# A change to a kernel

A Trainium2 kernel in Tile for eight cores. Each change is traced through the code before it is run; then its result is given, and at the end why.

## The inputs

From the reference program:

~~~python
kernel_name = 'mk_perceiver_d1_seqx_r4_9c2898'
~~~

The reference program's inputs, by name, type and shape, before any split over the cores:

~~~text
x: bfloat16 [16, 64, 1024]
ctx_4096: bfloat16 [16, 1024, 1024]
L0_xattn_x1_scale: bfloat16 [1]
L0_xattn_x1_zp: bfloat16 [1]
L0_xattn_x2_scale: bfloat16 [1]
L0_xattn_x2_zp: bfloat16 [1]
L0_attn_Wqkv: bfloat16 [1024, 1088]
L0_attn_Wo: bfloat16 [1024, 1024]
L0_ffn_weight: bfloat16 [1024, 1024]
L0_ffn_bias: bfloat16 [1024]
L0_ffn_gate_w: bfloat16 [8, 1024]
L0_ffn_in_channel_scale: bfloat16 [8, 1024]
L0_ffn_out_channel_scale: bfloat16 [8, 1024]
~~~

## The kernel

This version passes the check below.

~~~python
import numpy as np
import ml_dtypes
import concourse.tile as tile
from concourse import mybir
from concourse.libnrt import PhysicalAddress, get_dma_mask_from_physical, logical_to_physical_core_id
F32 = mybir.dt.float32
BF = mybir.dt.bfloat16
HF = mybir.dt.float16
ALU = mybir.AluOpType
ACT = mybir.ActivationFunctionType
AX = mybir.AxisListType
ENG = mybir.EngineType
NEG = -1e30
EPS = 1e-5
MAGIC = 1024.0
def input_shard_spec():
    ax = ("core_a", "core_b", "hbm")
    return {"x": (ax, None, None), "ctx_4096": (ax, None, None), "L0_ffn_weight": (ax, None)}
def _consts():
    bf = ml_dtypes.bfloat16
    r = np.arange(64)
    mB = np.where(r[None, :] > r[:, None], NEG, 0.0)
    slopes = 2.0 ** (-0.25 * (np.arange(32) + 1.0))
    def pad(m):
        o = np.zeros((128, m.shape[1]))
        o[:m.shape[0]] = m
        return o
    dd = np.concatenate([np.eye(64), np.eye(64)], axis=1)
    bl = np.concatenate([dd, np.ones((3, 128))])
    tl = np.concatenate([dd, np.tile(np.tile(r, 2)[None, :], (3, 1))])
    bones = np.kron(np.eye(2), np.ones((64, 64)))
    main = np.concatenate([np.eye(128), pad(mB), pad(mB.T), pad(bl), pad(tl), bones, dd.T], axis=1).astype(bf)
    def split3(v):
        v = v.astype(np.float64)
        hi = v.astype(bf)
        r1 = v - hi.astype(np.float64)
        lo = r1.astype(bf)
        return np.stack([hi, lo, (r1 - lo.astype(np.float64)).astype(bf)])
    order = [hb * 4 + j for j in range(4) for hb in range(8)]
    sB = split3((slopes[order][:, None] * r[None, :]).reshape(-1))
    sT = split3(np.repeat(slopes[order], 64))
    rows = np.concatenate([sB, sT], axis=1).astype(bf)
    return main, rows
def kernel(tc, ins, outs):
    nc = tc.nc
    V, S, G, T = nc.vector, nc.scalar, nc.gpsimd, nc.tensor
    out = outs[0]
    x_d, ctx_d = ins["x"], ins["ctx_4096"]
    wqkv_d, wo_d = ins["L0_attn_Wqkv"], ins["L0_attn_Wo"]
    w_d, bias_d, gw_d = ins["L0_ffn_weight"], ins["L0_ffn_bias"], ins["L0_ffn_gate_w"]
    ics_d, ocs_d = ins["L0_ffn_in_channel_scale"], ins["L0_ffn_out_channel_scale"]
    main_np, rows_np = _consts()
    main_d = nc.inline_tensor(main_np, name="k_main")
    rows_d = nc.inline_tensor(rows_np, name="k_rows")
    with tc.tile_pool(name="sb", bufs=1) as sb, \
         tc.tile_pool(name="ps", bufs=1, space=tile.bass.MemoryType.PSUM) as ps:
        def bank(i, shape, dt=F32):
            return ps.tile(shape, dt, tag=f"bank{i}", name=f"bank{i}")
        def st(shape, dt, name):
            return sb.tile(shape, dt, name=name)
        S.preload_act_table_set("natural_log_exp_and_others")
        def load(q, o, i):
            return q.dma_start(out=o, in_=i)
        x_sb = st([128, 1024], BF, "x_sb")
        sc = st([128, 4], BF, "sc")
        main = st([128, 704], BF, "main")
        wsh = st([128, 1024], BF, "wsh")
        wqkv = st([128, 8, 1088], BF, "wqkv")
        wo = st([128, 8, 1024], BF, "wo")
        bias = st([128, 1024], BF, "bias")
        NCH, CW = 4, 256
        ctx = [st([128, 2, 8, CW], BF, f"ctx{c}") for c in range(NCH)]
        snames = ["L0_xattn_x1_scale", "L0_xattn_x1_zp", "L0_xattn_x2_scale", "L0_xattn_x2_zp"]
        pieces = [(c, k0, b) for c in range(NCH) for k0 in (0, 4) for b in range(2)]
        def load_piece(c, k0, b):
            load(nc.sync, ctx[c][:, b, k0:k0 + 4],
                 ctx_d[b, k0 * 128:(k0 + 4) * 128, c * CW:(c + 1) * CW].rearrange("(kt p) n -> p kt n", p=128))
        load(nc.sync, x_sb[:], x_d[:, :, :].rearrange("b s d -> (b s) d"))
        load(nc.gpsimd, sc[:, 1:2], ins[snames[1]][:].partition_broadcast(128))
        for i in (2, 3, 0):
            load(nc.scalar, sc[:, i:i + 1], ins[snames[i]][:].partition_broadcast(128))
        for p in pieces:
            load_piece(*p)
        for i in range(2):
            load(nc.sync, wqkv[:, 2 * i:2 * i + 2], wqkv_d[i * 256:(i + 1) * 256, :].rearrange("(kt p) n -> p kt n", p=128))
        load(nc.sync, wsh[:], w_d[:, :])
        woS = st([128, 1024], BF, "woS")
        pid = nc.sync.partition_id()
        load(nc.sync, woS[:], wo_d[:, :].rearrange("(g blk d) n -> blk g d n", g=4, blk=8)[tile.bass.ds(pid, 1)].rearrange("a g d n -> (a g) d n"))
        for i in range(2, 4):
            load(nc.sync, wqkv[:, 2 * i:2 * i + 2], wqkv_d[i * 256:(i + 1) * 256, :].rearrange("(kt p) n -> p kt n", p=128))
        wo_v = wo_d[:, :].rearrange("(g blk d) n -> g d blk n", g=4, blk=8)
        for g in range(4):
            load(nc.sync, wo[g * 32:(g + 1) * 32], wo_v[g])
        load(nc.sync, bias[:], bias_d[:].partition_broadcast(128))
        cB = st([67, 32, 64], BF, "cB")
        cT = st([67, 32, 64], BF, "cT")
        load(nc.gpsimd, main[:, 0:128], main_d[:, 0:128])
        load(nc.gpsimd, main[:, 128:704], main_d[:, 128:704])
        load(nc.gpsimd, cB[64:67].rearrange("p a b -> p (a b)"), rows_d[:, 0:2048])
        load(nc.gpsimd, cT[64:67].rearrange("p a b -> p (a b)"), rows_d[:, 2048:4096])
        gw = st([8, 1024], BF, "gw")
        load(nc.gpsimd, gw[:], gw_d[:, :])
        ics = st([8, 1024], BF, "ics")
        load(nc.gpsimd, ics[:], ics_d[:, :])
        ocs = st([8, 1024], BF, "ocs")
        load(nc.gpsimd, ocs[:], ocs_d[:, :])
        ident = main[:, 0:128]
        blh = main[0:67, 256:384]
        tlh = main[0:67, 384:512]
        bones = main[:, 512:640]
        dd = main[:, 640:704]
        epst = st([128, 1], F32, "epst")
        vz = st([128, 2, 33], BF, "vz")
        scf = st([128, 4], F32, "scf")
        s1, z1, s2, z2 = (scf[:, i:i + 1] for i in range(4))
        der = st([128, 8], F32, "der")
        inv1, inv2, zm1, zm2, s12, nsz = (der[:, i:i + 1] for i in range(6))
        bn1 = st([128, 2, 6], F32, "bn1")
        bn2 = st([128, 4, 6], F32, "bn2")
        mv1 = st([128, 2], F32, "mv1")
        mv2 = st([128, 2], F32, "mv2")
        lr1 = st([128, 2], F32, "lr1")
        lr2 = st([128, 2], F32, "lr2")
        ab = st([128, 2], F32, "ab")
        qa = st([128, 1024], HF, "qa")
        q1c = st([128, 1024], HF, "q1c")
        rs = st([128, 2], F32, "rs")
        identh = st([128, 128], HF, "identh")
        q1T = st([128, 8, 128], HF, "q1T")
        xb = st([128, 1024], F32, "xb")
        x1 = st([128, 1024], F32, "x1")
        gwT = st([128, 8, 8], BF, "gwT")
        wmine = st([128, 1024], BF, "wmine")
        wall = st([128, 8, 1024], BF, "wall")
        wbmine = st([128, 16], BF, "wbmine")
        wball = st([128, 8, 16], BF, "wball")
        every = st([128, 8, 1024], BF, "every")
        mine = st([128, 1024], BF, "mine")
        xn = st([128, 1024], BF, "xn2")
        xT = st([128, 8, 128], BF, "xT2")
        dvar = st([128, 128], F32, "dvar")
        r2b = st([128, 128], F32, "r2b")
        ones32 = st([128, 128], F32, "ones32")
        wk4 = st([128, 8, 4, 32], BF, "wk4")
        qT = st([128, 8, 128], BF, "qT")
        kT = st([128, 128], BF, "kT")
        nm = st([128, 32], F32, "nm")
        dg = st([128, 4, 8, 64], BF, "dg")
        PT = st([128, 4, 8, 64], BF, "PT")
        rd = st([128, 4, 8], F32, "rd")
        av = st([128, 4, 8, 32], BF, "av")
        aT = st([128, 8, 128], BF, "aT")
        wbf = st([128, 1], F32, "wbf")
        x1m = st([128, 1024], BF, "x1m")
        onesb = st([128, 1], BF, "onesb")
        def rstd(lr, var, **kw):
            S.activation(lr[:, 0:1], var, ACT.Ln, bias=epst[:], **kw)
            S.activation(lr[:, 1:2], lr[:, 0:1], ACT.Exp, scale=-0.5)
            return lr[:, 1:2]
        def qscale(i, eng, lo=0, hi=4):
            c, k0, b = pieces[i]
            raw = ctx[c][:, b, k0 + lo:k0 + hi]
            if eng is not S:
                eng.tensor_scalar(raw.bitcast(HF), raw, inv2, zm2, ALU.mult, ALU.add)
            else:
                S.activation(raw.bitcast(HF), raw, ACT.Identity, bias=zm2, scale=inv2)
        def qclip(i, eng, lo=0, hi=4):
            c, k0, b = pieces[i]
            qf = ctx[c][:, b, k0 + lo:k0 + hi].bitcast(HF)
            eng.tensor_scalar(qf, qf, MAGIC, MAGIC + 255.0, ALU.max, ALU.min)
        def filler(n, o):
            for _ in range(n):
                T.matmul(o, lhsT=ident, rhs=main[:, 0:256], start=True, stop=True, skip_group_check=True)
        def s1_mm(c, k0):
            for kt in range(k0, k0 + 4):
                for b in range(2):
                    T.matmul(acc[c][b * 64:(b + 1) * 64], lhsT=q1T[:, kt, b * 64:(b + 1) * 64], rhs=ctx[c][:, b, kt].bitcast(HF),
                             start=kt == 0, stop=kt == 7)
        def evac1(c):
            sl = slice(c * CW, (c + 1) * CW)
            V.scalar_tensor_tensor(x1[:, sl], acc[c][:], s12, xb[:, sl], ALU.mult, ALU.add)
        def stats1(c):
            V.bn_stats(bn2[:, c], x1[:, c * CW:(c + 1) * CW])
        with tc.manual_schedule(engines={ENG.PE, ENG.Activation, ENG.DVE}), \
             tc.collective(replica_groups=[list(range(8))], shared_outs=[wball[:], wall[:], every[:]], sems=6) as cc:
            with tc.manual_schedule(engines={ENG.Pool}):
                V.memset(epst[:], EPS)
                G.memset(onesb[:], 1.0)
                G.memset(ones32[:], 1.0)
                V.memset(vz[:], 0.0)
                V.memset(vz[0:64, 0, 32:33], 1.0)
                V.memset(vz[64:128, 1, 32:33], 1.0)
                for i in range(2):
                    V.bn_stats(bn1[:, i], x_sb[:, i * 512:(i + 1) * 512])
                V.bn_aggr(mv1[:], bn1[:])
                m1, r1 = mv1[:, 0:1], rstd(lr1, mv1[:, 1:2])
                V.tensor_copy(scf[:, 2:4], sc[:, 2:4])
                V.reciprocal(inv2, s2)
                V.tensor_scalar(zm2, z2, MAGIC, None, ALU.add)
                qscale(0, V)
                qscale(1, S)
                V.tensor_copy(scf[:, 0:2], sc[:, 0:2])
                V.reciprocal(inv1, s1)
                V.tensor_scalar(zm1, z1, MAGIC, None, ALU.add)
                qclip(0, V)
                V.tensor_tensor(ab[:, 0:1], r1, inv1, ALU.mult)
                V.tensor_tensor(s12, s1, s2, ALU.mult)
                V.scalar_tensor_tensor(ab[:, 1:2], ab[:, 0:1], m1, zm1, ALU.mult, ALU.subtract)
                V.scalar_tensor_tensor(nsz, s12, -1.0, zm2, ALU.mult, ALU.mult)
                V.tensor_scalar(qa[:], x_sb[:], ab[:, 0:1], ab[:, 1:2], ALU.mult, ALU.subtract)
                qscale(2, S)
                qscale(3, G)
                V.tensor_copy(identh[:], ident)
                V.tensor_scalar(qa[:], qa[:], MAGIC, MAGIC + 255.0, ALU.max, ALU.min)
                qclip(1, V)
                V.tensor_scalar(q1c[:], qa[:], zm1, None, ALU.subtract)
                fb = bank(7, [128, 256])
                for _ in range(21):
                    T.matmul(fb[:, 0:128], lhsT=ident, rhs=ident, start=True, stop=True, skip_group_check=True)
                qt = bank(4, [128, 8, 128], HF)
                for kt in range(8):
                    T.transpose(qt[:, kt], q1c[:, kt * 128:(kt + 1) * 128], identh[:])
                filler(4, fb[:])
                qscale(4, V)
                qclip(2, V)
                qscale(5, S)
                qscale(6, S)
                qclip(4, V)
                V.tensor_copy(q1T[:, 0:4], qt[:, 0:4])
                V.tensor_copy(q1T[:, 4:8], qt[:, 4:8])
                ones = st([128, 1], HF, "ones")
                G.memset(ones[:], 1.0)
                onef = st([128, 1], F32, "onef")
                G.memset(onef[:], 1.0)
                rsp = bank(5, [128, 1])
                acc = [bank(c, [128, CW]) for c in range(NCH)]
                qclip(3, V)
                qscale(7, G)
                s1_mm(0, 0)
                for kt in range(8):
                    T.matmul(rsp[:], lhsT=q1T[:, kt], rhs=ones[:], start=kt == 0, stop=kt == 7)
                filler(2, fb[:])
                qclip(5, V)
                qscale(8, V)
                V.tensor_tensor(rs[:, 1:2], rsp[:], nsz, ALU.mult)
                for c in range(4):
                    sl = slice(c * 256, c * 256 + 256)
                    G.tensor_scalar(xb[:, sl], x_sb[:, sl], onef[:], rs[:, 1:2], ALU.mult, ALU.add)
                s1_mm(0, 4)
                filler(1, fb[:])
                qscale(9, S)
                qclip(8, V)
                qclip(6, V)
                qclip(7, V)
                s1_mm(1, 0)
                filler(1, fb[:])
                qscale(10, S)
                evac1(0)
                qclip(9, V)
                stats1(0)
                s1_mm(1, 4)
                filler(2, fb[:])
                qscale(11, G)
                qscale(12, S)
                qscale(13, S)
                evac1(1)
                qclip(10, V)
                stats1(1)
                s1_mm(2, 0)
                filler(1, fb[:])
                qclip(11, V)
                s1_mm(2, 4)
                filler(3, fb[:])
                tpg = bank(6, [128, 8, 8], BF)
                for kt in range(8):
                    T.transpose(tpg[:, kt], gw[:, kt * 128:(kt + 1) * 128], ident[0:8, 0:8])
                qscale(14, V)
                qclip(12, V)
                qclip(14, V)
                qclip(13, V)
                s1_mm(3, 0)
                qscale(15, S, 0, 2)
                S.copy(gwT[:], tpg[:])
                qscale(15, V, 2, 4)
                qclip(15, V, 0, 2)
                qclip(15, V, 2, 4)
                evac1(2)
                stats1(2)
                s1_mm(3, 4)
                evac1(3)
                stats1(3)
                G.tensor_copy(cB[0:64], main[0:64, 128:192].unsqueeze(1).to_broadcast([64, 32, 64]))
                G.tensor_copy(cT[0:64], main[0:64, 192:256].unsqueeze(1).to_broadcast([64, 32, 64]))
            sB = []
            def sB_const(j):
                s = bank(4 + j, [128, 8, 64])
                T.matmul(s[:], lhsT=blh, rhs=cB[:, j * 8:(j + 1) * 8], start=True, stop=False, skip_group_check=True)
                sB.append(s)
            for j in range(3):
                sB_const(j)
            kv = bank(1, [128, 512])
            filler(4, kv[:, 192:448])
            V.bn_aggr(mv2[:], bn2[:])
            m2 = mv2[:, 0:1]
            V.tensor_scalar(xn[:, 0:512], x1[:, 0:512], m2, None, ALU.subtract)
            V.tensor_scalar(xn[:, 512:1024], x1[:, 512:1024], m2, None, ALU.subtract)
            V.tensor_scalar(dvar[:], ident, mv2[:, 1:2], None, ALU.mult)
            r2 = rstd(lr2, mv2[:, 1:2])
            tpa = [bank(0, [128, 4, 128], BF), bank(2, [128, 4, 128], BF)]
            varb = bank(7, [128, 128])
            def x_T(kt):
                T.transpose(tpa[kt // 4][:, kt % 4], xn[:, kt * 128:(kt + 1) * 128], ident)
            for kt in range(8):
                x_T(kt)
            V.tensor_copy(xT[:, 0:4], tpa[0][:])
            V.tensor_copy(xT[:, 4:8], tpa[1][:])
            T.matmul(varb[:], lhsT=ones32[:], rhs=dvar[:], start=True, stop=True)
            S.activation(r2b[:], varb[:], ACT.Ln, bias=epst[:])
            S.activation(r2b[:], r2b[:], ACT.Exp, scale=-0.5)
            tpw = bank(7, [128, 8, 128], BF)
            for i in range(4):
                wk_ins = G.tensor_copy(wk4[:, 2 * i:2 * i + 2], wqkv[:, 2 * i:2 * i + 2, 1024:1056].unsqueeze(2).to_broadcast([128, 2, 4, 32]))
            qpb = [bank(2, [128, 2, 128]), bank(0, [128, 2, 128]), bank(3, [128, 4, 128])]
            qp = [(qpb[0], 0), (qpb[0], 1), (qpb[1], 0), (qpb[1], 1)] + [(qpb[2], i) for i in range(4)]
            def kv_mm(kt):
                T.matmul(kv[:, 0:128], lhsT=wk4[:, kt].rearrange("p a b -> p (a b)"), rhs=xT[:, kt], start=kt == 0, stop=kt == 7, skip_group_check=True)
                T.matmul(kv[:, 128:160], lhsT=xT[:, kt], rhs=wqkv[:, kt, 1056:1088], start=False, stop=kt == 7, skip_group_check=True)
            def q_mm(ms, kt):
                for m in ms:
                    T.matmul(qp[m][0][:, qp[m][1]], lhsT=wqkv[:, kt, m * 128:(m + 1) * 128], rhs=xT[:, kt],
                             start=kt == 0 and qp[m][1] == 0, stop=kt == 7, skip_group_check=True)
            for kt in range(8):
                q_mm((4, 5, 6, 7), kt)
                if kt == 1:
                    for ht in range(8):
                        T.transpose(tpw[:, ht], wsh[:, ht * 128:(ht + 1) * 128], ident)
                if kt >= 1:
                    kv_mm(kt - 1)
                if kt == 5:
                    q_mm((0, 1, 2, 3), 0)
                    q_mm((0, 1, 2, 3), 1)
                    sB_const(3)
            kv_mm(7)
            for ms in ((2, 3), (0, 1)):
                for kt in range(2, 8):
                    q_mm(ms, kt)
            S.activation(wmine[:, 0:1024], tpw[:].rearrange("p a b -> p (a b)"), ACT.Sign)
            S.activation(woS[:], woS[:], ACT.Identity, scale=-1.0 / 1024.0, accum_out=wbf[:])
            S.activation(wbmine[:], wbf[:].to_broadcast([128, 16]), ACT.Copy)
            inc = cc.remote_dma_broadcast_einops(
                wball[:], wbmine[:],
                remote_sem=cc.sems[0], repeat="R p f -> S p R f")
            cc.wait_inc(cc.sems[0], inc, acquire=[wball[:]])
            inc = cc.remote_dma_broadcast_einops(
                wall[:], wmine[:],
                remote_sem=cc.sems[5], repeat="R p f -> S p R f")
            cc.wait_inc(cc.sems[5], inc, acquire=[wall[:]])
            V.scalar_tensor_tensor(kT[:], kv[:, 0:128], 32.0 ** -0.5, r2b[:], ALU.mult, ALU.mult)
            for b in range(2):
                bp = slice(b * 64, (b + 1) * 64)
                S.activation(vz[bp, b, 0:32], kv[bp, 128:160], ACT.Copy, scale=r2[bp])
            for i, (h0, n) in ((2, (4, 4)), (1, (2, 2)), (0, (0, 2))):
                V.tensor_tensor(qT[:, h0:h0 + n], qpb[i][:], r2b[:].unsqueeze(1).to_broadcast([128, n, 128]), ALU.mult)
            sT = [bank(j, [128, 8, 64]) for j in range(4)]
            def sT_const(j):
                T.matmul(sT[j][:], lhsT=tlh, rhs=cT[:, j * 8:(j + 1) * 8], start=True, stop=False, skip_group_check=True)
            for hb in (4, 5, 6, 7, 2, 3, 0, 1):
                if hb == 2:
                    sT_const(3)
                for j in range(4):
                    for b in range(2):
                        jp, bq = slice(32 * j, 32 * j + 32), slice(64 * b, 64 * b + 64)
                        T.matmul(sB[j][bq, hb], lhsT=qT[jp, hb, bq], rhs=kT[jp, bq], start=False, stop=hb == 1,
                                 skip_group_check=True, tile_position=(32 * j, 64 * b))
            for j in range(3):
                sT_const(j)
            def sT_qk(j):
                for b in range(2):
                    jp, bq = slice(32 * j, 32 * j + 32), slice(64 * b, 64 * b + 64)
                    T.matmul(sT[j][bq], lhsT=kT[jp, bq], rhs=qT[jp, :, bq], start=False, stop=False,
                             skip_group_check=True, tile_position=(32 * j, 64 * b))
            pv = [None] * 4
            def vmax(j):
                V.tensor_reduce(nm[:, j * 8:(j + 1) * 8], sB[j][:], AX.X, ALU.max, negate=True)
            def diag(j, eng, h0, n):
                if eng is S:
                    for h in range(h0, h0 + n):
                        S.activation(dg[:, j, h], dd, ACT.Copy, scale=nm[:, j * 8 + h:j * 8 + h + 1])
                    return
                eng.tensor_tensor(dg[:, j, h0:h0 + n], dd.unsqueeze(1).to_broadcast([128, n, 64]),
                                  nm[:, j * 8 + h0:j * 8 + h0 + n].unsqueeze(2).to_broadcast([128, n, 64]), ALU.mult)
            def sub_max(j):
                T.matmul(sT[j][:], lhsT=bones, rhs=dg[:, j], start=False, stop=True, skip_group_check=True)
            def exp(j):
                S.activation(PT[:, j], sT[j][:], ACT.Exp)
            def PV(j):
                pv[j] = bank(4 + j, [128, 8, 33]) if j else pv4[:, 0:264].rearrange("p (a b) -> p a b", b=33)
                for hb in range(8):
                    for b in range(2):
                        T.matmul(pv[j][b * 64:(b + 1) * 64, hb], lhsT=PT[:, j, hb], rhs=vz[:, b], start=True, stop=True, skip_group_check=True)
            def norm(j):
                V.reciprocal(rd[:, j], pv[j][:, :, 32])
                V.tensor_tensor(av[:, j].rearrange("p (h g) d -> p g h d", h=2),
                                pv[j][:, :, 0:32].rearrange("p (g h) d -> p g h d", h=2),
                                rd[:, j].rearrange("p (g h) -> p g h", h=2).unsqueeze(3).to_broadcast([128, 4, 2, 32]), ALU.mult)
            def a_T(j):
                for half in range(2):
                    T.transpose(tpx[j % 2][:, 4 * half + j], av[:, j, half * 4:half * 4 + 4].rearrange("p a b -> p (a b)"), ident)
            def a_copy(j, eng):
                (S.copy if eng is S else V.tensor_copy)(aT[:, j:j + 5:4], tpx[j % 2][:, j:j + 5:4])
            def Wo(c, j, ii=(0, 1)):
                for i in ii:
                    for blk in (j, j + 4):
                        T.matmul(op_of[c, i], lhsT=wo[:, blk, (2 * c + i) * 128:(2 * c + i + 1) * 128], rhs=aT[:, blk],
                                 start=blk == 0 and (i == 0 or c == 3), stop=False, skip_group_check=True)
            def mean(j):
                for blk in (j, j + 4):
                    T.matmul(mo[:], lhsT=aT[:, blk], rhs=wball[:, blk, 0:1], start=blk == 0, stop=blk == 7)
            def x1_T(c, ii=(0, 1)):
                for i in ii:
                    T.matmul(op_of[c, i], lhsT=x1m[:, (2 * c + i) * 128:(2 * c + i + 1) * 128], rhs=ident,
                             start=False, stop=True, skip_group_check=True)
            vmax(0)
            diag(0, G, 0, 5)
            diag(0, S, 5, 3)
            for j in range(4):
                sT_qk(j)
            vmax(1)
            diag(1, G, 2, 4)
            diag(1, S, 6, 2)
            vmax(2)
            diag(1, V, 0, 2)
            vmax(3)
            diag(2, G, 4, 4)
            diag(2, V, 0, 4)
            diag(3, G, 3, 5)
            diag(3, V, 0, 3)
            pv4 = bank(4, [128, 512])
            def pf(n):
                for _ in range(n):
                    T.matmul(pv4[:, 264:512], lhsT=ident, rhs=main[:, 0:248], start=True, stop=True, skip_group_check=True)
            pf(1)
            sub_max(0)
            exp(0)
            pf(2)
            sub_max(1)
            exp(1)
            pf(2)
            PV(0)
            norm(0)
            sub_max(2)
            exp(2)
            PV(1)
            norm(1)
            sub_max(3)
            tpx = [bank(0, [128, 8, 128], BF)] * 2
            opb = [bank((4, 1, 2, 3)[c], [128, 2, 128]) for c in range(4)]
            op_of = {(c, i): opb[c][:, i] for c in range(4) for i in range(2)}
            a_T(0)
            a_copy(0, S)
            exp(3)
            PV(2)
            tpx[1] = bank(5, [128, 8, 128], BF)
            a_T(1)
            a_copy(1, V)
            norm(2)
            Wo(0, 0)
            Wo(1, 0)
            PV(3)
            norm(3)
            Wo(2, 0)
            a_T(2)
            a_copy(2, S)
            Wo(0, 1)
            a_T(3)
            a_copy(3, S)
            op7 = bank(0, [128, 128])
            op_of[3, 1] = op7[:]
            Wo(3, 0)
            Wo(1, 1)
            mo = bank(7, [128, 1])
            for j in range(3):
                mean(j)
            Wo(2, 1)
            mean(3)
            Wo(3, 1)
            cm = st([128, 1], F32, "cm")
            for j in range(4):
                mean(j)
            V.tensor_tensor(cm[:], mo[:], m2, ALU.subtract)
            for c in range(4):
                sl = slice(c * 256, c * 256 + 256)
                V.tensor_scalar(x1m[:, sl], x1[:, sl], cm[:], None, ALU.add)
            x3T = st([128, 8, 128], BF, "x3T")
            sqT = st([128, 8, 128], BF, "sqT")
            Wo(0, 2)
            Wo(0, 3)
            Wo(1, 2)
            x1_T(0)
            Wo(1, 3)
            for c in (1, 2, 3):
                if c < 3:
                    x1_T(c)
                if c < 2:
                    Wo(c + 1, 2)
                    Wo(c + 1, 3)
            for i in range(2):
                Wo(3, 2, (i,))
                Wo(3, 3, (i,))
                x1_T(3, (i,))
            lg = bank(6, [128, 8])
            ss = bank(7, [128, 1])
            def logit(c):
                for kt in (2 * c, 2 * c + 1):
                    T.matmul(lg[:], lhsT=x3T[:, kt], rhs=gwT[:, kt], start=kt == 0, stop=kt == 7)
            def sumsq(c):
                for kt in (2 * c, 2 * c + 1):
                    T.matmul(ss[:], lhsT=sqT[:, kt], rhs=onesb[:, 0:1], start=kt == 0, stop=kt == 7)
            for c in range(4):
                k2 = slice(2 * c, 2 * c + 2)
                if c == 3:
                    V.tensor_copy(x3T[:, 6], op_of[3, 0])
                    S.copy(x3T[:, 7], op_of[3, 1])
                    V.tensor_tensor(sqT[:, 6], x3T[:, 6], x3T[:, 6], ALU.mult)
                    S.activation(sqT[:, 7], x3T[:, 7], ACT.Square)
                elif c == 1:
                    V.tensor_copy(x3T[:, k2], opb[c][:])
                    V.tensor_tensor(sqT[:, k2], x3T[:, k2], x3T[:, k2], ALU.mult)
                else:
                    S.copy(x3T[:, k2], opb[c][:])
                    (V if c == 2 else G).tensor_tensor(sqT[:, k2], x3T[:, k2], x3T[:, k2], ALU.mult)
            x2t = bank(5, [128, 8, 128], BF)
            ff = bank(4, [128, 256])
            logit(0)
            logit(1)
            filler(2, ff[:])
            logit(2)
            logit(3)
            filler(1, ff[:])
            for c in range(4):
                sumsq(c)
            for kt in range(8):
                T.transpose(x2t[:, kt], x3T[:, kt], ident)
            lr3 = st([128, 2], F32, "lr3")
            r3 = rstd(lr3, ss[:], scale=1.0 / 1024.0)
            nmx = st([128, 2], F32, "nmx")
            V.tensor_reduce(nmx[:, 0:1], lg[:], AX.X, ALU.max, negate=True)
            lgs = st([128, 8], F32, "lgs")
            V.tensor_scalar(lgs[:], lg[:], nmx[:, 0:1], None, ALU.add)
            E_ = st([128, 8], BF, "E_")
            filler(3, ff[:])
            Z = st([128, 4], F32, "Z")
            S.activation(E_[:], lgs[:], ACT.Exp, scale=r3, accum_out=Z[:, 0:1])
            x2b = st([128, 1024], BF, "x2b")
            def resid(half):
                sl = slice(half * 512, half * 512 + 512)
                V.scalar_tensor_tensor(x2b[:, sl], x2t[:, half * 4:half * 4 + 4].rearrange("p a b -> p (a b)"), cm[:], bias[:, sl],
                                       ALU.subtract, ALU.add)
            resid(0)
            rp = bank(3, [8, 128], BF)
            T.transpose(rp[:], E_[:], ident)
            filler(2, ff[:])
            ET = st([8, 128], BF, "ET")
            S.copy(ET[:], rp[:])
            V.reciprocal(Z[:, 1:2], Z[:, 0:1])
            G.tensor_scalar(Z[:, 3:4], r3, Z[:, 1:2], Z[:, 1:2], ALU.mult, ALU.mult)
            xsT = st([128, 8, 128], BF, "xsT")
            isp = [bank(0, [128, 2, 128]), bank(2, [128, 2, 128]), bank(1, [128, 4, 128])]
            for kt in (0, 1, 4, 5, 6, 7, 2, 3):
                o = isp[2][:, kt - 4] if kt >= 4 else isp[kt // 2][:, kt % 2]
                T.matmul(o, lhsT=ics[:, kt * 128:(kt + 1) * 128], rhs=ET[:], start=True, stop=True)
            isb = st([128, 4, 128], BF, "isb")
            S.copy(isb[:, 0:2], isp[2][:, 0:2])
            S.copy(isb[:, 2:4], isp[2][:, 2:4])
            for q in range(4):
                k2 = slice(2 * q, 2 * q + 2)
                V.tensor_tensor(xsT[:, k2], isp[q][:] if q < 2 else isb[:, 2 * q - 4:2 * q - 2], x3T[:, k2], ALU.mult)
            osc = st([128, 1024], F32, "osc")
            def oscale(half):
                sl = slice(half * 512, half * 512 + 512)
                osp = bank(4 if half == 0 else 3, [128, 512])
                T.matmul(osp[:], lhsT=ET[:], rhs=ocs[:, sl], start=True, stop=True)
                S.activation(osc[:, sl], osp[:], ACT.Copy, scale=Z[:, 3:4])
            oscale(0)
            tmp = st([128, 1024], BF, "tmp")
            for c in range(4):
                sl = slice(c * 256, c * 256 + 256)
                y = bank((6, 7, 0, 1)[c], [128, 2, 128])
                for kt in range(8):
                    T.matmul(y[:], lhsT=xsT[:, kt], rhs=wall[:, 2 * c:2 * c + 2, kt * 128:(kt + 1) * 128], start=kt == 0, stop=kt == 7)
                V.tensor_tensor(tmp[:, sl], y[:].rearrange("p a b -> p (a b)"), osc[:, sl], ALU.mult)
                V.tensor_tensor(mine[:, sl], tmp[:, sl], x2b[:, sl], ALU.add)
                if c == 0:
                    oscale(1)
                    resid(1)
            outv = out[:, :, :].rearrange("(r b) s d -> (b s) r d", r=8)
            for arm in tc.SwitchCoreId([ENG.Pool, ENG.SP], n=128):
                rank = arm.logical % 8
                root = PhysicalAddress.from_phys(
                    logical_to_physical_core_id(arm.logical - rank, arm.node_id_4), node_id=arm.node_id_4)
                if rank == 0:
                    cc.wait_entry_barrier(synchronizes=[every[:]])
                    for c in range(4):
                        sl = slice(c * 256, c * 256 + 256)
                        mask = 0
                        tot = 0
                        for r in range(1, 8):
                            ph = logical_to_physical_core_id(arm.logical + r, arm.node_id_4)
                            tot += bin(get_dma_mask_from_physical(ph, int(arm) % 128)).count("1")
                        if c == 0:
                            nc.sync.dma_start(out=outv[:, 0, sl], in_=mine[:, sl])
                            sl1 = slice(256, 512)
                            nc.sync.dma_start(out=outv[:, 0, sl1], in_=mine[:, sl1])
                        elif c > 1:
                            nc.sync.dma_start(out=outv[:, 0, sl], in_=mine[:, sl])
                        cc.wait_inc(cc.sems[1 + c], tot, acquire=[every[:, :, sl]])
                        nc.sync.dma_start(out=outv[:, 1:8, sl], in_=every[:, 1:8, sl])
                else:
                    m = get_dma_mask_from_physical(int(arm) % 128, root.phys)
                    for c in range(4):
                        sl = slice(c * 256, c * 256 + 256)
                        cc.remote_dma(every[:, rank, sl], mine[:, sl], remote_sem=cc.sems[1 + c],
                                      pid=root.pnc, routing_id=root.rid, dma_engine_mask=m)
~~~

## The check

Each version is built for the chip and then run in the instruction-level simulator with its race detector on. The run must end, and the outputs must be finite and agree with the reference within bounds. A version can fail by a data race, a semaphore race, a deadlock, NaN or inf, wrong values, a read of memory that it has not written, or a refusal by the build. The simulator fills memory that was never written with NaN and refuses most reads of bytes that still belong to an earlier tile. Tile gives a tile its slot at its first write; tiles of one tag take their slots in the order in which the code first writes them, while other ready work may be reordered; a deadlock over slots is found when the kernel is built.

## Change 1, to the kernel above

~~~diff
--- before.py
+++ after.py
@@ -111,7 +111,7 @@
         bones = main[:, 512:640]
         dd = main[:, 640:704]
         epst = st([128, 1], F32, "epst")
-        vz = st([128, 2, 33], BF, "vz")
+        vs = st([128, 2, 32], BF, "vs")
         scf = st([128, 4], F32, "scf")
         s1, z1, s2, z2 = (scf[:, i:i + 1] for i in range(4))
         der = st([128, 8], F32, "der")
@@ -148,8 +148,7 @@
         nm = st([128, 32], F32, "nm")
         dg = st([128, 4, 8, 64], BF, "dg")
         PT = st([128, 4, 8, 64], BF, "PT")
-        rd = st([128, 4, 8], F32, "rd")
-        av = st([128, 4, 8, 32], BF, "av")
+        rd = st([128, 4, 256], F32, "rd")
         aT = st([128, 8, 128], BF, "aT")
         wbf = st([128, 1], F32, "wbf")
         x1m = st([128, 1024], BF, "x1m")
@@ -188,9 +187,7 @@
                 V.memset(epst[:], EPS)
                 G.memset(onesb[:], 1.0)
                 G.memset(ones32[:], 1.0)
-                V.memset(vz[:], 0.0)
-                V.memset(vz[0:64, 0, 32:33], 1.0)
-                V.memset(vz[64:128, 1, 32:33], 1.0)
+                V.memset(vs[:, 1], 1.0)
                 for i in range(2):
                     V.bn_stats(bn1[:, i], x_sb[:, i * 512:(i + 1) * 512])
                 V.bn_aggr(mv1[:], bn1[:])
@@ -357,9 +354,7 @@
                 remote_sem=cc.sems[5], repeat="R p f -> S p R f")
             cc.wait_inc(cc.sems[5], inc, acquire=[wall[:]])
             V.scalar_tensor_tensor(kT[:], kv[:, 0:128], 32.0 ** -0.5, r2b[:], ALU.mult, ALU.mult)
-            for b in range(2):
-                bp = slice(b * 64, (b + 1) * 64)
-                S.activation(vz[bp, b, 0:32], kv[bp, 128:160], ACT.Copy, scale=r2[bp])
+            S.activation(vs[:, 0], kv[:, 128:160], ACT.Copy, scale=r2)
             for i, (h0, n) in ((2, (4, 4)), (1, (2, 2)), (0, (0, 2))):
                 V.tensor_tensor(qT[:, h0:h0 + n], qpb[i][:], r2b[:].unsqueeze(1).to_broadcast([128, n, 128]), ALU.mult)
             sT = [bank(j, [128, 8, 64]) for j in range(4)]
@@ -395,20 +390,20 @@
             def exp(j):
                 S.activation(PT[:, j], sT[j][:], ACT.Exp)
             def PV(j):
-                pv[j] = bank(4 + j, [128, 8, 33]) if j else pv4[:, 0:264].rearrange("p (a b) -> p a b", b=33)
-                for hb in range(8):
-                    for b in range(2):
-                        T.matmul(pv[j][b * 64:(b + 1) * 64, hb], lhsT=PT[:, j, hb], rhs=vz[:, b], start=True, stop=True, skip_group_check=True)
+                if j:
+                    pv[j] = bank(4 + j, [128, 512])
+                for i in range(2):
+                    for hb in range(8):
+                        g, h = hb // 2, hb % 2
+                        for b in range(2):
+                            o = (2 * i + h) * 128 + b * 64
+                            bp = slice(b * 64, (b + 1) * 64)
+                            T.matmul(pv[j][g * 32:(g + 1) * 32, o:o + 64], lhsT=vs[bp, 1 - i], rhs=PT[bp, j, hb],
+                                     start=True, stop=True, skip_group_check=True, tile_position=(64 * b, 32 * g))
             def norm(j):
-                V.reciprocal(rd[:, j], pv[j][:, :, 32])
-                V.tensor_tensor(av[:, j].rearrange("p (h g) d -> p g h d", h=2),
-                                pv[j][:, :, 0:32].rearrange("p (g h) d -> p g h d", h=2),
-                                rd[:, j].rearrange("p (g h) -> p g h", h=2).unsqueeze(3).to_broadcast([128, 4, 2, 32]), ALU.mult)
-            def a_T(j):
-                for half in range(2):
-                    T.transpose(tpx[j % 2][:, 4 * half + j], av[:, j, half * 4:half * 4 + 4].rearrange("p a b -> p (a b)"), ident)
-            def a_copy(j, eng):
-                (S.copy if eng is S else V.tensor_copy)(aT[:, j:j + 5:4], tpx[j % 2][:, j:j + 5:4])
+                V.reciprocal(rd[:, j], pv[j][:, 0:256])
+                V.tensor_tensor(aT[:, j:j + 5:4], pv[j][:, 256:512].rearrange("p (a b) -> p a b", b=128),
+                                rd[:, j].rearrange("p (a b) -> p a b", b=128), ALU.mult)
             def Wo(c, j, ii=(0, 1)):
                 for i in ii:
                     for blk in (j, j + 4):
@@ -437,6 +432,7 @@
             diag(3, G, 3, 5)
             diag(3, V, 0, 3)
             pv4 = bank(4, [128, 512])
+            pv[0] = pv4
             def pf(n):
                 for _ in range(n):
                     T.matmul(pv4[:, 264:512], lhsT=ident, rhs=main[:, 0:248], start=True, stop=True, skip_group_check=True)
@@ -446,7 +442,7 @@
             pf(2)
             sub_max(1)
             exp(1)
-            pf(2)
+            pf(1)
             PV(0)
             norm(0)
             sub_max(2)
@@ -454,57 +450,42 @@
             PV(1)
             norm(1)
             sub_max(3)
-            tpx = [bank(0, [128, 8, 128], BF)] * 2
+            exp(3)
             opb = [bank((4, 1, 2, 3)[c], [128, 2, 128]) for c in range(4)]
+            op7 = bank(0, [128, 128])
             op_of = {(c, i): opb[c][:, i] for c in range(4) for i in range(2)}
-            a_T(0)
-            a_copy(0, S)
-            exp(3)
-            PV(2)
-            tpx[1] = bank(5, [128, 8, 128], BF)
-            a_T(1)
-            a_copy(1, V)
-            norm(2)
+            op_of[3, 1] = op7[:]
             Wo(0, 0)
             Wo(1, 0)
+            PV(2)
+            norm(2)
+            Wo(2, 0)
+            Wo(3, 0)
             PV(3)
             norm(3)
-            Wo(2, 0)
-            a_T(2)
-            a_copy(2, S)
-            Wo(0, 1)
-            a_T(3)
-            a_copy(3, S)
-            op7 = bank(0, [128, 128])
-            op_of[3, 1] = op7[:]
-            Wo(3, 0)
-            Wo(1, 1)
-            mo = bank(7, [128, 1])
-            for j in range(3):
-                mean(j)
-            Wo(2, 1)
+            mo = bank(5, [128, 1])
+            mean(0)
+            mean(1)
+            for c in range(4):
+                Wo(c, 1)
+            mean(2)
+            Wo(0, 2)
+            Wo(1, 2)
             mean(3)
-            Wo(3, 1)
             cm = st([128, 1], F32, "cm")
-            for j in range(4):
-                mean(j)
             V.tensor_tensor(cm[:], mo[:], m2, ALU.subtract)
             for c in range(4):
                 sl = slice(c * 256, c * 256 + 256)
                 V.tensor_scalar(x1m[:, sl], x1[:, sl], cm[:], None, ALU.add)
             x3T = st([128, 8, 128], BF, "x3T")
             sqT = st([128, 8, 128], BF, "sqT")
-            Wo(0, 2)
+            Wo(2, 2)
             Wo(0, 3)
-            Wo(1, 2)
             x1_T(0)
             Wo(1, 3)
-            for c in (1, 2, 3):
-                if c < 3:
-                    x1_T(c)
-                if c < 2:
-                    Wo(c + 1, 2)
-                    Wo(c + 1, 3)
+            x1_T(1)
+            Wo(2, 3)
+            x1_T(2)
             for i in range(2):
                 Wo(3, 2, (i,))
                 Wo(3, 3, (i,))
~~~

### Trace

1. Hunks in order.
 - `vz` [128,2,33] becomes `vs` [128,2,32] bf16.
 - `rd` grows to [128,4,256] F32 and `av` goes.
 - The three `vz` memsets become `V.memset(vs[:, 1], 1.0)`.
 - The two per-batch V copies become one `S.activation(vs[:, 0], kv[:, 128:160], ACT.Copy, scale=r2)`.
 - `PV` now writes transposed blocks, with K=64 and `tile_position=(64 * b, 32 * g)`, into banks 4 to 7.
 - `norm` writes `aT` directly, and `a_T` and `a_copy` go.
 - `pv[0] = pv4` is added and one `pf(2)` becomes `pf(1)`.
 - The `tpx` tiles in banks 0 and 5 go. `op7` stays in bank 0 and is named earlier. `mo` moves from bank 7 to bank 5.
 - The `Wo`, `mean` and `x1_T` order changes, and the repeated mean pass goes.

2. Are all bytes of `vs` written before PV reads them? `vs[:, 1]` gets ones from the early memset on all 128 partitions. `vs[:, 0]` gets 32 columns from the activation, also on 128 partitions. PV reads `vs[bp, 1 - i]`, which is index 1 at i=0 and index 0 at i=1. Both are covered, and no printed reader of `vz` or `av` survives. `r2` is [128,1] in SBUF, and a ScalarE read of PSUM is legal.

3. Is the PV arithmetic right? `sT_qk` puts the key on partition b*64+k and (hb, q) on the free axis, so `PT[bp, j, hb]` is [64 keys, 64 queries]. With `vs[bp, 0]` as lhsT of [64,32], the output is [32 d, 64 q], which fits `pv[j][g*32:(g+1)*32, o:o+64]`.
 - First trip, i=0, hb=0, b=0: g=0, h=0, o=0, ones. The key sum lands on partitions 0-31.
 - Middle trip, i=1, hb=3, b=0: g=1, h=1, o=384, partitions 32-63.
 - Last trip, i=1, hb=7, b=1: g=3, h=1, o=(2+1)*128+64=448, partitions 96-127, columns 448-511.
 All 512 columns of all four quadrants are filled, which is exactly one 2 KiB bank.

4. Does `norm` place heads as before? The old path put source head 2g+h at av index 4h+g. Transposing half h then gave partition 32g+d and block 4h+j. Now hb=2g+h lands at partition 32g+d and column h*128+token after the offset of 256. The output `aT[:, j:j+5:4]` takes blocks j and j+4, and for j=3 it is 3:8:4, giving 3 and 7. The map is identical. The multiply has one PSUM input and one SBUF input, which suits VectorE.

5. Do the start flags hurt? Each PV matmul is a complete group with start=True. It clears bits in its bank and quadrant but leaves data alone. No open accumulation shares banks 4 to 7 at that time: sB is finished before vmax, and `pf` on `pv4[:, 264:512]` occurs only before PV(0), which overwrites those columns. The flags are harmless.

6. Which PE row tiles write which bank in PV? For j=0, i=0, hb=0 two adjacent instructions are issued:
 - b=0: lhsT on partitions 0-63, position (0, 0), output bank 4, partitions 0-31, columns 0-63.
 - b=1: lhsT on partitions 64-127, position (64, 0), output bank 4, partitions 0-31, columns 64-127.
 The row groups are disjoint, so the array may run both at once; the Trainium skill's TensorE page describes such row tiles starting about 4 ns apart. Does anything part them? Both are on PE, so only queue order stands between them, and no wait is written. Tile's bank tracking leaves two TensorE instructions to queue order, which does not suffice across row tiles. The Trainium skill's PSUM page says that two TensorE writes from different row tiles of one tiling mode into one bank × quadrant raise PSUM_COLLISION, or give wrong sums for tiny widths. Here the width is 64 fp32 columns. Disjoint columns do not help, since the rule goes by bank and quadrant.

7. Could the earlier tiled matmuls already do this? `sB[j][bq, hb]` uses row tile 32j, and each j has its own bank 4+j. The two b values differ in column tile 64b, hence in quadrants. `sT_qk(j)` likewise pairs row tile 32j with bank j. The const matmuls and `sub_max` use 67 or 128 rows, not the 32 rows of these row tiles, so they are in another tiling mode. The old PV contracted all 128 partitions against zero-padded `vz`, so it had no row tiles. The pattern of step 6 is new, and it recurs at the middle trip hb=3 (quadrant 1, columns 128-191 and 192-255 at i=0) and at the last, hb=7.

8. Slots. Bank 4 goes sB0, pv4, opb[0]; `Wo(0, 0)` waits for norm(0), which is issued earlier and needs only PV(0). Bank 1 waits for exp(1), bank 2 for exp(2), and banks 3 and 0 for exp(3) and exp(0); exp(3) follows sub_max(3), ahead of `Wo(0, 0)` on PE. Bank 5 goes sB1, pv[1], mo, x2t; `mean(0)` waits for norm(1), and x2t waits for the cm read. Bank 7 goes pv[3], ss. Bank 6 goes pv[2], lg. No cycle appears.

9. Accumulation coverage. c=0 receives j=0,1,2,3 then x1_T(0). c=1 and c=2 receive the same four before their x1_T. c=3 gets 0 and 1, then 2 and 3 per i inside the last loop. `mean` runs 0,1,2,3 once, with start at blk 0 and stop at blk 7. x1_T(0) follows cm and x1m, which need mean(3), already issued. The removed second mean pass only repeated the same sum.

10. Space. `rd` grows from 128 to 4096 bytes and `av` frees 2048, so growth is under 2 KiB. The printed tiles sum to roughly 184 KB against about 208 KiB, which leaves ample room. The partition starts 0, 32, 64 and 96 match the tile positions. For a 64-row by 32-column tile the Trainium skill does not say that it is refused.

11. Weighing. Data map, coverage, slots and space hold. The one fault is the pair of row tiles 0 and 64 writing one bank and quadrant back to back inside every PV, with nothing ordering them. It is met first at PV(0). The remaining doubt is whether the detector models concurrency between row tiles. The expected result is a reported PSUM bank conflict.

Verdict before the run: it fails with a data race (chance of passing: 27 in 100).

### Result

The version failed with a data race.

~~~text
concourse.bass_interp.WorkerRaceCondition: Worker process crashed during simulation: 4 (exit code 1)
Worker 4 raised bass_rust.PsumBankConflict: PSUM bank conflict (core 3): PE WRITE(bank4_657) and the earlier PE WRITE(bank4_657) both use PSUM bank 1, partitions 0-31, and nothing orders them: the earlier instruction is PE instruction #621 and engine PE is only synchronized with PE instructions through #611. PSUM collision: two Tensor Engine matmuls from different row tiles (stationary operands at SBUF partitions 0 and 64, tiling mode 64x32) write the same PSUM bank quadrant (partitions 0-31 and 0-31) without ordering. The PE array runs different row tiles of one tiling mode concurrently; on t [cut]
Prior Instruction I-666 :  PE Matmult wait:S[Activation_88]>=26 out=[dt.float32@bank4_657_set:[[512, 32], [1, 64]]] in=[dt.bfloat16@PT_194_set:[[2048, 64], [1, 64]], dt.bfloat16@vs_160_set+32:[[64, 64], [1, 32]]] start_tensor_calc=True stop_tensor_calc=True tile_size=(64, 32) tile_position=(0, 0) ldweights=False  layer=timed_kernel
Current Instruction I-667 :  PE Matmult out=[dt.float32@bank4_657_set+64:[[512, 32], [1, 64]]] in=[dt.bfloat16@PT_194_set+131072:[[2048, 64], [1, 64]], dt.bfloat16@vs_160_set+4128:[[64, 64], [1, 32]]] start_tensor_calc=True stop_tensor_calc=True tile_size=(64, 32) tile_position=(64, 0) ldweights=False  layer=timed_kernel
Prior Instruction Traceback:
File "kernel.py", line 446, in kernel
PV(0)
File "kernel.py", line 401, in PV
T.matmul(pv[j][g * 32:(g + 1) * 32, o:o + 64], lhsT=vs[bp, 1 - i], rhs=PT[bp, j, hb],
~~~

## Trying a fix

Step 6 found this: I-666 and I-667 are hb=0, b=0 and b=1 of PV(0), row tiles 0 and 64 in bank4_657. PV needs one row tile per bank quadrant; zero-masked `vs` with K=128 supplies it for every j, i and hb, keeping the transposed output.

~~~diff
--- before.py
+++ after.py
@@ -112,5 +112,5 @@
         dd = main[:, 640:704]
         epst = st([128, 1], F32, "epst")
-        vs = st([128, 2, 32], BF, "vs")
+        vs = st([128, 2, 2, 32], BF, "vs")
         scf = st([128, 4], F32, "scf")
         s1, z1, s2, z2 = (scf[:, i:i + 1] for i in range(4))
@@ -188,5 +188,7 @@
                 G.memset(onesb[:], 1.0)
                 G.memset(ones32[:], 1.0)
-                V.memset(vs[:, 1], 1.0)
+                V.memset(vs[:], 0.0)
+                V.memset(vs[0:64, 1, 0], 1.0)
+                V.memset(vs[64:128, 1, 1], 1.0)
                 for i in range(2):
                     V.bn_stats(bn1[:, i], x_sb[:, i * 512:(i + 1) * 512])
@@ -355,5 +357,7 @@
             cc.wait_inc(cc.sems[5], inc, acquire=[wall[:]])
             V.scalar_tensor_tensor(kT[:], kv[:, 0:128], 32.0 ** -0.5, r2b[:], ALU.mult, ALU.mult)
-            S.activation(vs[:, 0], kv[:, 128:160], ACT.Copy, scale=r2)
+            for b in range(2):
+                bp = slice(b * 64, (b + 1) * 64)
+                S.activation(vs[bp, 0, b], kv[bp, 128:160], ACT.Copy, scale=r2[bp])
             for i, (h0, n) in ((2, (4, 4)), (1, (2, 2)), (0, (0, 2))):
                 V.tensor_tensor(qT[:, h0:h0 + n], qpb[i][:], r2b[:].unsqueeze(1).to_broadcast([128, n, 128]), ALU.mult)
@@ -398,7 +402,6 @@
                         for b in range(2):
                             o = (2 * i + h) * 128 + b * 64
-                            bp = slice(b * 64, (b + 1) * 64)
-                            T.matmul(pv[j][g * 32:(g + 1) * 32, o:o + 64], lhsT=vs[bp, 1 - i], rhs=PT[bp, j, hb],
-                                     start=True, stop=True, skip_group_check=True, tile_position=(64 * b, 32 * g))
+                            T.matmul(pv[j][g * 32:(g + 1) * 32, o:o + 64], lhsT=vs[:, 1 - i, b], rhs=PT[:, j, hb],
+                                     start=True, stop=True, skip_group_check=True, tile_position=(0, 32 * g))
             def norm(j):
                 V.reciprocal(rd[:, j], pv[j][:, 0:256])
~~~

Each PV matmul spans all 128 rows, so no two row tiles meet in a bank. Rows of the other batch multiply finite PT values by zero, leaving sums over the 64 wanted keys. `vs` takes 256 bytes per partition instead of 128. Column tiles 0, 32, 64 and 96 match the output quadrants. The remaining risk is a fault in the new slot or Wo order that the crash hid, or a refusal of the 128 by 32 tile; both look small. Chance of passing: 88 in 100.

The patched version passed the check.

The run confirms that PV with one row tile clears the conflict and that nothing later fails the check; the patched version was not run on a chip. The patch cures the fault and keeps the transposed output. It gives up the K=64 contraction per batch with its possible overlap of row tiles, and the single activation. No hunk was tested alone.

## Why change 1 failed

The PSUM page gives the deciding rule: two TensorE writes from different row tiles of one tiling mode may not meet unordered in one bank × quadrant, and Tile leaves two TensorE instructions to queue order. Before the change, full-height contractions against the zero-padded `vz` kept PV to one row tile.

A chip would be harmed: that page measured error 1004 from row tiles at 4 or more fp32 columns per matmul, and here there are 64.

The trace in hindsight. The real cause was reached. Step 6 decided it, and step 7 rightly found what had protected the old PV and why `sB` and `sT_qk` are safe. One clause of step 5 is too wide if it is taken for every PV: during PV(2) and PV(3) the group that `Wo(0, 0)` opened in bank 4 is still unfinished. Its conclusion holds, because those two write only banks 6 and 7. The result settles step 11's doubt: the detector does model row-tile concurrency. The patched version's pass supports steps 3, 4, 8, 9 and 10 on head map, slots, coverage and space, since it keeps the output layout of PV, `norm`, `rd` and the later order. The build accepted the 64-row, 32-column tile, as the message shows it running. Harm on a chip was not run for this kernel.

To carry over. When a change splits a full 128-row contraction into row tiles, list for each pair of matmuls that no wait orders the stationary start partition and the output's bank and 32-partition quadrant. Different row tiles of one tiling mode writing one quadrant of one bank need ordering even if their columns are disjoint.
